# A change to a kernel

A Trainium2 kernel in Tile for eight cores. Each change is traced through the code before it is run; then its result is given, and at the end why.

## The inputs

From the reference program:

~~~python
kernel_name = 'mk_sandwich_d1_jaxref_r4_60825c'
~~~

The reference program's inputs, by name, type and shape, before any split over the cores:

~~~text
L0_attn_hidden_states: bfloat16 [4, 1024, 512]
L0_attn_Wq: bfloat16 [2048, 512]
L0_attn_bq: bfloat16 [2048]
L0_attn_Wk: bfloat16 [512, 512]
L0_attn_bk: bfloat16 [512]
L0_attn_Wv: bfloat16 [512, 512]
L0_attn_bv: bfloat16 [512]
L0_attn_Wo: bfloat16 [512, 2048]
L0_ffn_gate_w: bfloat16 [32, 512]
L0_ffn_bias_corr: bfloat16 [32]
L0_ffn_up_w: bfloat16 [32, 256, 512]
L0_ffn_down_w: bfloat16 [32, 512, 256]
L0_ffn_shared_up_w: bfloat16 [1024, 512]
L0_ffn_shared_down_w: bfloat16 [512, 1024]
~~~

## The kernel

This version passes the check below.

~~~python
import contextlib
import numpy as np
import concourse.bass as bass
import concourse.tile as tile
from concourse import mybir
from concourse.libnrt import PhysicalAddress, get_dma_mask_from_physical, logical_to_physical_core_id
F = mybir.dt.float32
B = mybir.dt.bfloat16
U32 = mybir.dt.uint32
A = mybir.AluOpType
AF = mybir.ActivationFunctionType
X = mybir.AxisListType.X
PSUM = bass.MemoryType.PSUM
POOL = mybir.EngineType.Pool
GROUPS = [list(range(8))]
PAD = -(2.0 ** 99)
HIT = -(2.0 ** 100)
def input_shard_spec():
    c8 = ("core_a", "core_b", "hbm")
    return {
        "L0_attn_hidden_states": (("core_a", "core_b"), "hbm", None),
        "L0_attn_Wq": (c8, None),
        "L0_attn_Wk": (c8, None),
        "L0_attn_Wv": (c8, None),
        "L0_attn_Wo": (None, c8),
        "L0_ffn_up_w": (c8, None, None),
        "L0_ffn_down_w": (c8, None, None),
        "L0_ffn_shared_up_w": (c8, None),
        "L0_ffn_shared_down_w": (None, c8),
    }
def _phys(arm, rank):
    return logical_to_physical_core_id(arm.logical - arm.logical % 8 + rank)
def _mask(arm, src, dst):
    return get_dma_mask_from_physical(_phys(arm, src), _phys(arm, dst))
def _send(cc, arm, dst_rank, out_ap, in_ap, sem, **kw):
    pa = PhysicalAddress.from_phys(_phys(arm, dst_rank))
    cc.remote_dma(out_ap, in_ap, remote_sem=sem, pid=pa.pnc, routing_id=pa.rid,
                  dma_engine_mask=_mask(arm, arm.logical % 8, dst_rank), **kw)
def _constants():
    p = np.arange(128)
    e, rt = p // 32, p % 32
    c = {}
    c["ident"] = np.eye(128)
    c["tri"] = (p[:, None] <= p[None, :])
    same = e[:, None] == e[None, :]
    c["pre"] = same & (rt[:, None] < rt[None, :])
    c["inc"] = same & (rt[:, None] <= rt[None, :])
    c["iota"] = np.tile(np.arange(256)[None, :], (128, 1))
    c["row"] = 128 * rt[:, None]
    cb = np.concatenate([np.asarray(v, np.float32) for v in c.values()], 1)
    cols, off = {}, 0
    for k, v in c.items():
        cols[k] = (off, v.shape[1])
        off += v.shape[1]
    f = {}
    f["slot"] = p[:, None] + 128 * np.arange(2)[None, :]
    f["trash"] = 3968.0 + p[:, None] + 128 * (np.arange(8)[None, :] % 2)
    cf = np.concatenate([np.asarray(v, np.float32) for v in f.values()], 1)
    off = 0
    for k, v in f.items():
        cols[k] = (off, v.shape[1])
        off += v.shape[1]
    return cb, cf, cols
def kernel(tc, ins, outs):
    import ml_dtypes
    nc = tc.nc
    V = nc.vector
    i = {k[3:]: v[tuple(slice(None) for _ in v.shape)] for k, v in ins.items()}
    out = outs[0][:, :, :]
    xin = i["attn_hidden_states"]
    cb_, cf_, ccol = _constants()
    ctb = nc.inline_tensor(cb_.astype(ml_dtypes.bfloat16), name="ctb")
    ctf = nc.inline_tensor(cf_, name="ctf")
    xg = nc.dram_tensor("xg", [4096, 512], B)
    dense = nc.dram_tensor("dense", [4096 + 256, 512], B)
    with contextlib.ExitStack() as st:
        sb = st.enter_context(tc.tile_pool(name="sb", bufs=1))
        wk = st.enter_context(tc.tile_pool(name="wk", bufs=2))
        ps = st.enter_context(tc.tile_pool(name="ps", bufs=1, space=PSUM))
        def trp():
            return ps.tile([128, 8, 128], B, name="tr", tag="mm", bufs=4)
        def mmp(shape):
            return ps.tile(shape, F, name="mm", tag="mm", bufs=4)
        def pair(which):
            return ps.tile([128, 2, 512], F, name="pr" + which, tag="pr" + which)
        def after(dma, ins):
            tc.add_manual_dep(dma.ins, ins.ins.name,
                              mybir.DependencyInfo(mybir.DependencyClass.Sync, mybir.DependencyReason.DATA),
                              reason="the send takes the DMA engines first")
        def transpose8(blocks, dst, eng):
            tp = trp()
            for n, b_ in enumerate(blocks):
                nc.tensor.transpose(tp[:, n, :], b_, ident)
            n = len(blocks)
            if eng == "a":
                nc.scalar.copy(dst, tp[:, 0:n, :])
            else:
                V.tensor_copy(dst, tp[:, 0:n, :])
        nc.scalar.preload_act_table_set("natural_log_exp_and_others")
        x = sb.tile([128, 4, 512], B, name="x")
        cst = sb.tile([128, cb_.shape[1]], B, name="cst")
        csf = sb.tile([128, cf_.shape[1]], F, name="csf")
        early = sb.tile([128, 16384], B, name="early", tag="FIN")
        def part_of(o, cnt, pat=None, **kw):
            ap = early[:, o:o + cnt]
            return ap.rearrange(pat, **kw) if pat else ap
        xnT = part_of(0, 2048, "p (a f) -> p a f", a=4)
        wkvn = part_of(2048, 1024, "p (n f) -> p n f", n=2)
        wkvs = part_of(3072, 512)
        wkv = part_of(6144, 4096, "p (r f) -> p r f", r=8)
        wqs = part_of(10240, 1024)
        won = part_of(11264, 1024, "p (a f) -> p a f", a=4)
        sun = part_of(12288, 512)
        sdn = part_of(12800, 512, "p (a f) -> p a f", a=4)
        wqn = part_of(13312, 1024, "p (a f) -> p a f", a=2)
        xT = part_of(14336, 2048, "p (t a f) -> p t a f", t=4, a=4)
        eun = sb.tile([128, 4, 2, 512], B, name="eun", tag="HS")
        edn = sb.tile([128, 4, 4, 256], B, name="edn", tag="YE")
        ld = nc.sync.dma_start
        la = nc.scalar.dma_start
        ld(out=cst[:, 0:128], in_=ctb[:, 0:128])
        for n, name in enumerate(("attn_Wk", "attn_Wv")):
            la(out=wkvn[0:64, n, :], in_=i[name])
        for t in range(4):
            ld(out=x[:, t, :], in_=xin[0, t * 128:(t + 1) * 128, :])
        ld(out=wqn, in_=i["attn_Wq"].rearrange("(h p) c -> p h c", p=128))
        gwn = sb.tile([32, 512], B, name="gwn")
        la(out=gwn[:], in_=i["ffn_gate_w"])
        brow = sb.tile([2, 1024], B, name="brow")
        V.memset(brow[:, 0:512], 1.0)
        bqn = sb.tile([16, 128], B, name="bqn")
        gbr = sb.tile([1, 32], B, name="gbr")
        nc.gpsimd.dma_start(out=brow[0:1, 0:512], in_=i["attn_bk"].unsqueeze(0))
        nc.gpsimd.dma_start(out=brow[0:1, 512:1024], in_=i["attn_bv"].unsqueeze(0))
        ld(out=won, in_=i["attn_Wo"].rearrange("(o p) e -> p o e", p=128))
        ld(out=sun, in_=i["ffn_shared_up_w"])
        ld(out=sdn, in_=i["ffn_shared_down_w"].rearrange("(o p) e -> p o e", p=128))
        nc.gpsimd.dma_start(out=bqn[:], in_=i["attn_bq"].rearrange("(h d) -> h d", d=128))
        nc.gpsimd.dma_start(out=gbr[:], in_=i["ffn_bias_corr"].unsqueeze(0))
        ld(out=cst[:, 128:], in_=ctb[:, 128:])
        ld(out=csf[:], in_=ctf[:])
        zero = sb.tile([128, 544], B, name="zero")
        nc.gpsimd.memset(zero[:], 0.0)
        def C(name):
            o, n = ccol[name]
            return (csf if name in ("slot", "trash") else cst)[:, o:o + n]
        ident = C("ident")
        iota = C("iota")
        ones = sb.tile([128, 128], B, name="ones")
        V.memset(ones[:], 1.0)
        wu = sb.tile([128, 512], B, name="wu")
        V.memset(wu[:], 0.0)
        def const(v, name):
            t_ = sb.tile([128, 1], F, name=name)
            V.memset(t_[:], v)
            return t_
        eps5, eps6, neg1, one = const(1e-5, "eps5"), const(1e-6, "eps6"), const(-1.0, "neg1"), const(1.0, "one")
        def ln_stats(src, name, mv=None):
            s6 = wk.tile([128, 6], F, name=name + "6", tag="s6")
            V.bn_stats(s6[:], src)
            if mv is None:
                mv = wk.tile([128, 2], F, name=name + "mv", tag="mv")[:]
            V.bn_aggr(mv, s6[:])
            rs = wk.tile([128, 1], F, name=name + "rs", tag="rs", bufs=4)
            nc.scalar.activation(rs[:], mv[:, 1:2], AF.Ln, bias=eps5[:])
            nc.scalar.activation(rs[:], rs[:], AF.Exp, scale=-0.5)
            return mv, rs
        st.enter_context(tc.manual_schedule(engines={mybir.EngineType.PE, mybir.EngineType.Activation, mybir.EngineType.DVE, POOL}))
        xn = sb.tile([128, 4, 512], B, name="xn", tag="N")
        mvx = sb.tile([128, 4, 2], F, name="mvx")
        big = sb.tile([128, 16384], B, name="big", tag="BIG")
        sqT = big[:, 0:8192].rearrange("p (h f) -> p h f", h=16)
        wqT = big[:, 8192:16384].rearrange("p (h c f) -> p h c f", h=16, c=4)
        wqd = big[:, 8192:16384].rearrange("p (r f) -> p r f", r=8)
        def xn_turn(t, eng):
            transpose8([xn[:, t, cc * 128:cc * 128 + 128] for cc in range(4)], xnT[:, :, t * 128:t * 128 + 128], eng)
        tp = trp()
        for n in range(2):
            for cc in range(4):
                nc.tensor.transpose(tp[:, n * 4 + cc, 0:64], wkvn[0:64, n, cc * 128:cc * 128 + 128], ident[0:64, 0:64])
        nc.scalar.copy(wkvs.rearrange("p (a f) -> p a f", a=8), tp[:, :, 0:64])
        def warm(n):
            wp = pair("n")
            for _ in range(n):
                nc.tensor.matmul(wp[:, 0, :], lhsT=ones[:], rhs=wu[:], start=True, stop=True)
        warm(4)
        with tc.collective(replica_groups=GROUPS, shared_outs=[wkv], sems=1, stream="wkv") as cc_:
            (s0,) = cc_.sems
            inc = cc_.remote_dma_broadcast_einops(wkv, wkvs, remote_sem=s0, repeat="R p f -> S p R f")
            cc_.wait_inc(s0, inc, acquire=[wkv])
        def ln1(t):
            _, rs = ln_stats(x[:, t, :], f"l1{t}", mvx[:, t, :])
            return lambda: V.tensor_scalar(xn[:, t, :], x[:, t, :], mvx[:, t, 0:1], rs[:], A.subtract, A.mult)
        turn = [ln1(0), ln1(1)]
        turn[0]()
        turn[1]()
        transpose8([wqn[:, h, cc * 128:cc * 128 + 128] for h in range(2) for cc in range(4)],
                   wqs.rearrange("p (h f) -> p h f", f=128), "a")
        with tc.collective(replica_groups=GROUPS, shared_outs=[wqd], sems=1, stream="wq") as cc_:
            (s0,) = cc_.sems
            inc = cc_.remote_dma_broadcast_einops(wqd, wqs, remote_sem=s0, repeat="R p f -> S p R f")
            wq_sent = cc_.last_trigger
            cc_.wait_inc(s0, inc, acquire=[wqd])
        after(ld(out=eun[:], in_=i["ffn_up_w"].rearrange("e (h p) d -> p e h d", p=128)), wq_sent)
        after(ld(out=edn[:], in_=i["ffn_down_w"].rearrange("e (o p) h -> p e o h", p=128)), wq_sent)
        turn = [ln1(2), ln1(3)]
        turn[0]()
        turn[1]()
        xn_turn(0, "a")
        xn_turn(1, "a")
        gwp = trp()
        for cc in range(4):
            nc.tensor.transpose(gwp[:, cc, 0:32], gwn[:, cc * 128:cc * 128 + 128], ident[0:32, 0:32])
        gwT = sb.tile([128, 4, 32], B, name="gwT")
        V.tensor_copy(gwT[:], gwp[:, 0:4, 0:32])
        bvp = mmp([128, 512])
        nc.tensor.matmul(bvp[:], lhsT=ones[0:1, :], rhs=brow[0:1, 512:1024], start=True, stop=True)
        bvb = sb.tile([128, 4, 128], F, name="bvb")
        nc.scalar.copy(bvb[:].rearrange("p g e -> p (g e)"), bvp[:])
        bqp = trp()
        nc.tensor.transpose(bqp[:, 0, 0:16], bqn[:], ident[0:16, 0:16])
        bq = sb.tile([128, 16], F, name="bq")
        bq1 = sb.tile([128, 16], F, name="bq1")
        V.tensor_copy(bq[:], bqp[:, 0, 0:16])
        V.tensor_scalar(bq1[:], bq[:], 1.0, None, A.add)
        warm(2)
        xn_turn(2, "a")
        xn_turn(3, "v")
        wonp = sb.tile([128, 2, 4, 128], B, name="wonp")
        for a in range(2):
            for hh in range(2):
                for c in range(2):
                    nc.gpsimd.tensor_copy(wonp[:, a, :, 64 * c + 32 * hh:64 * c + 32 * hh + 32],
                                          won[:, :, 128 * hh + 64 * a + 32 * c:128 * hh + 64 * a + 32 * c + 32])
        def wkvT(n, cc):
            return wkv[:, :, n * 256 + cc * 64:n * 256 + cc * 64 + 64]
        sk = sb.tile([128, 4, 512], B, name="sk", tag="S")
        vx = sb.tile([128, 4, 4, 129], B, name="vx", tag="T")
        nc.gpsimd.memset(vx[:, :, :, 128:129], 1.0)
        for t in range(4):
            kp = mmp([128, 512])
            for cc in range(4):
                nc.tensor.matmul(kp[:], lhsT=xnT[:, cc, t * 128:t * 128 + 128], rhs=wkvT(0, cc), start=cc == 0, stop=False)
            nc.tensor.matmul(kp[:], lhsT=ones[0:2, :], rhs=brow[:, 0:512], start=False, stop=True)
            ek = wk.tile([128, 512], B, name="ek", tag="em")
            nc.scalar.activation(ek[:], kp[:], AF.Exp, bias=neg1[:])
            V.scalar_tensor_tensor(out=sk[:, t, :], in0=ek[:], scalar=1.0, in1=kp[:], op0=A.min, op1=A.max)
            vp = mmp([128, 512])
            for cc in range(4):
                nc.tensor.matmul(vp[:], lhsT=xnT[:, cc, t * 128:t * 128 + 128], rhs=wkvT(1, cc), start=cc == 0, stop=cc == 3)
            V.tensor_tensor(vx[:, t, :, 0:128], vp[:].rearrange("p (g e) -> p g e", g=4), bvb[:], A.add)
        def woT(h):
            return wst[:, h // 2, (h % 2) * 512:(h % 2) * 512 + 512]
        def wg(h):
            return wst[:, h // 2, 1024 + (h % 2) * 64:1024 + (h % 2) * 64 + 64]
        def suT(hb, cc):
            return sst[:, hb, cc * 128:cc * 128 + 128]
        def sdT(hb):
            return sst[:, hb, 512:1024]
        kv = sb.tile([128, 4, 129], B, name="kv")
        ksb = sb.tile([128, 4, 32], B, name="ksb")
        def qhead(h):
            qp = mmp([128, 512])
            for cc in range(4):
                nc.tensor.matmul(qp[:], lhsT=wqT[:, h, cc, :], rhs=xnT[:, cc, :], start=cc == 0, stop=cc == 3)
            eq = wk.tile([128, 512], B, name="eq", tag="eq", bufs=3)
            nc.scalar.activation(eq[:], qp[:], AF.Exp, bias=bq[:, h:h + 1])
            em = wk.tile([128, 512], B, name="em", tag="em")
            V.tensor_scalar(em[:], eq[:], 1.0, None, A.min)
            V.scalar_tensor_tensor(out=sqT[:, h, :], in0=qp[:], scalar=bq1[:, h:h + 1], in1=em[:], op0=A.add, op1=A.max)
        rr = {}
        def norm(j):
            np_ = pair("n")[:, 0, :]
            for q4 in range(4):
                nc.tensor.matmul(np_[32 * q4:32 * q4 + 32, :], lhsT=ksb[:, j // 2, :], rhs=sqT[:, 2 * j + q4 % 2, :],
                                 start=True, stop=True, tile_position=(0, 32 * q4))
            r = rr[j] = wk.tile([128, 512], F, name="r", tag="r")
            nc.scalar.activation(r[:], np_, AF.Ln, bias=eps6[:])
            nc.scalar.activation(r[:], r[:], AF.Exp, scale=-1.0)
        def attend(j):
            ap_ = pair("a")
            for a in range(2):
                for q4 in range(4):
                    c0 = 64 * a + 32 * (q4 // 2)
                    nc.tensor.matmul(ap_[32 * q4:32 * q4 + 32, a, :], lhsT=kv[:, j // 2, c0:c0 + 32], rhs=sqT[:, 2 * j + q4 % 2, :],
                                     start=True, stop=True, tile_position=(0, 32 * q4))
            V.tensor_tensor(sqT[:, 2 * j:2 * j + 2, :], ap_[:], rr[j][:].unsqueeze(1).broadcast_to([128, 2, 512]), A.mult)
        zps = {}
        def proj(t, heads=range(16)):
            if t not in zps:
                zps[t] = (mmp([128, 512])[:], mmp([128, 64])[:]) if t == 0 else (lambda q: (q[:, 0, :], q[:, 1, 0:64]))(pair("na"[t % 2]))
            z, lz = zps[t]
            for h in heads:
                at = sqT[:, h, t * 128:t * 128 + 128]
                nc.tensor.matmul(z, lhsT=at, rhs=woT(h), start=h == 0, stop=h == 15)
                nc.tensor.matmul(lz, lhsT=at, rhs=wg(h), start=h == 0, stop=h == 15)
        gbg = sb.tile([128, 2, 32], F, name="gbg")
        gb, ngs = gbg[:, 0, :], gbg[:, 1, :]
        lx = sb.tile([128, 4, 32], F, name="lx")
        def gate_terms():
            gbp = mmp([128, 2, 32])
            nc.tensor.matmul(gbp[:, 0, :], lhsT=ones[0:1, :], rhs=gbr[:], start=True, stop=True)
            for cc in range(4):
                nc.tensor.matmul(gbp[:, 1, :], lhsT=ones[:], rhs=gwT[:, cc, :], start=cc == 0, stop=cc == 3)
            V.tensor_copy(gb, gbp[:, 0, :])
            V.tensor_scalar(ngs, gbp[:, 1, :], -1.0, None, A.mult)
            lxp = mmp([128, 4, 32])
            for t in range(4):
                for cc in range(4):
                    nc.tensor.matmul(lxp[:, t, :], lhsT=xT[:, t, cc, :], rhs=gwT[:, cc, :], start=cc == 0, stop=cc == 3)
            V.tensor_copy(lx[:], lxp[:])
        qhead(0)
        qhead(1)
        kvs = sb.tile([128, 516], B, name="kvs")
        for g2 in range(2):
            kvp = mmp([128, 2, 129])
            for gg in range(2):
                g = g2 * 2 + gg
                for t in range(4):
                    nc.tensor.matmul(kvp[:, gg, :], lhsT=sk[:, t, g * 128:g * 128 + 128], rhs=vx[:, t, g, :], start=t == 0, stop=t == 3)
            if g2:
                V.tensor_copy(kvs[:, g2 * 258:g2 * 258 + 258], kvp[:].rearrange("p g e -> p (g e)"))
            else:
                nc.scalar.copy(kvs[:, g2 * 258:g2 * 258 + 258], kvp[:].rearrange("p g e -> p (g e)"))
        kvr = sb.tile([128, 516], B, name="kvr")
        with tc.collective(replica_groups=GROUPS, shared_outs=[kvr[:]], sems=1, stream="kv") as cc_:
            (s0,) = cc_.sems
            for arm in tc.SwitchCoreId([POOL], n=128):
                r_ = arm.logical % 8
                _send(cc_, arm, r_ ^ 1, kvr[:], kvs[:], s0)
                cc_.wait_inc(s0, _mask(arm, r_ ^ 1, r_).bit_count(), acquire=[kvr[:]])
        wst = sb.tile([128, 8, 1152], B, name="wst", tag="WO")
        sst = sb.tile([128, 8, 1024], B, name="sst")
        wos = sb.tile([128, 1152], B, name="wos")
        sos = sb.tile([128, 1024], B, name="sos")
        transpose8([wonp[:, h, ob, :] for h in range(2) for ob in range(4)],
                   wos[:, 0:1024].rearrange("p (h f) -> p h f", f=128), "v")
        transpose8([sun[:, cc * 128:cc * 128 + 128] for cc in range(4)] + [sdn[:, ob, :] for ob in range(4)],
                   sos[:].rearrange("p (h f) -> p h f", f=128), "a")
        wgp = mmp([128, 2, 32])
        for h in range(2):
            for ob in range(4):
                nc.tensor.matmul(wgp[:, h, :], lhsT=wonp[:, h, ob, :], rhs=gwT[:, ob, :], start=ob == 0, stop=ob == 3)
        wgo = wos[:, 1024:1152].rearrange("p (h a f) -> p h a f", h=2, a=2)
        V.tensor_copy(wgo[:, :, 0, :], wgp[:])
        V.tensor_tensor(wgo[:, :, 1, :], wgp[:], wgo[:, :, 0, :], A.subtract)
        with tc.collective(replica_groups=GROUPS, shared_outs=[wst[:]], sems=1, stream="wo") as cc_:
            (s0,) = cc_.sems
            inc = cc_.remote_dma_broadcast_einops(wst[:], wos[:], remote_sem=s0, repeat="R p f -> S p R f")
            cc_.wait_inc(s0, inc, acquire=[wst[:]])
        with tc.collective(replica_groups=GROUPS, shared_outs=[sst[:]], sems=1, stream="sh") as cc_:
            (s0,) = cc_.sems
            inc = cc_.remote_dma_broadcast_einops(sst[:], sos[:], remote_sem=s0, repeat="R p f -> S p R f")
            wo_sent = cc_.last_trigger
            cc_.wait_inc(s0, inc, acquire=[sst[:]])
        dflat = dense[:, :].rearrange("(a b) c -> a (b c)", b=34).rearrange("a (n f) -> a n f", n=32)
        for n in range(4):
            after(ld(out=dflat[:, 8 * n:8 * n + 8, :], in_=zero[:].unsqueeze(1).broadcast_to([128, 8, 544])), wo_sent)
        for j in range(8):
            if j == 1:
                V.tensor_tensor(kv[:].rearrange("p g e -> p (g e)"), kvs[:], kvr[:], A.add)
                V.tensor_copy(ksb[:], kv[:, :, 128:129].broadcast_to([128, 4, 32]))
            if j > 0:
                qhead(2 * j)
                qhead(2 * j + 1)
            if j > 1:
                attend(j - 2)
            if j > 0:
                norm(j - 1)
        for t in (0, 2):
            transpose8([x[:, t + k, cc * 128:cc * 128 + 128] for k in range(2) for cc in range(4)],
                       xT[:, t:t + 2].rearrange("p t a f -> p (t a) f"), "a")
        proj(0, range(0, 4))
        attend(6)
        norm(7)
        gate_terms()
        proj(0, range(4, 10))
        attend(7)
        proj(0, range(10, 14))
        x1 = sb.tile([128, 4, 512], F, name="x1")
        x1n = sb.tile([128, 4, 512], B, name="x1n", tag="S")
        x1T = sb.tile([128, 4, 512], B, name="x1T", tag="T")
        mall = sb.tile([128, 32, 4], B, name="mall")
        wall = sb.tile([128, 32, 4], B, name="wall")
        gsp = sb.tile([128, 4, 12], F, name="gsp")
        mkp = sb.tile([128, 4, 36], F, name="mkp")
        m8 = sb.tile([128, 2, 4, 8], F, name="m8")
        nc.gpsimd.memset(gsp[:], PAD)
        nc.gpsimd.memset(mkp[:], PAD)
        nc.gpsimd.memset(mkp[:, :, 32:33], HIT)
        scp = sb.tile([128, 4, 33], F, name="scp")
        nc.gpsimd.memset(scp[:, :, 32:33], 1e-20)
        cs = sb.tile([128, 4], F, name="cs")
        xgp = xg[:, :].rearrange("(r t p) c -> t r p c", r=8, t=4)
        def norms(t):
            zp, lz = zps[t]
            u = x1[:, t, :]
            s6 = wk.tile([128, 6], F, name=f"s6{t}", tag="s6")
            V.bn_stats(s6[:], zp)
            yield
            mv = wk.tile([128, 2], F, name=f"mv{t}", tag="mva")
            V.bn_aggr(mv[:], s6[:])
            rs = wk.tile([128, 1], F, name=f"rsa{t}", tag="rsa")
            nc.scalar.activation(rs[:], mv[:, 1:2], AF.Ln, bias=eps5[:])
            nc.scalar.activation(rs[:], rs[:], AF.Exp, scale=-0.5)
            yield
            V.scalar_tensor_tensor(out=u, in0=zp, scalar=rs[:], in1=x[:, t, :], op0=A.mult, op1=A.add)
            V.tensor_tensor(cs[:, t:t + 1], mv[:, 0:1], rs[:], A.mult)
            yield
            nmu = wk.tile([128, 1], F, name="nmu", tag="nmu")
            V.scalar_tensor_tensor(out=nmu[:], in0=cs[:, t:t + 1], scalar=-1.0, in1=mvx[:, t, 0:1], op0=A.mult, op1=A.subtract)
            sq = wk.tile([128, 512], B, name="sq", tag="eq", bufs=3)
            rs2 = wk.tile([128, 1], F, name=f"rsb{t}", tag="rsb")
            nc.scalar.activation(sq[:], u, AF.Square, bias=nmu[:], accum_out=rs2[:])
            nc.scalar.activation(rs2[:], rs2[:], AF.Ln, scale=1.0 / 512, bias=eps5[:])
            nc.scalar.activation(rs2[:], rs2[:], AF.Exp, scale=-0.5)
            lg = wk.tile([128, 32], F, name="lg", tag="lg")
            V.scalar_tensor_tensor(out=lg[:], in0=lz[:, 0:32], scalar=rs[:], in1=lx[:, t, :], op0=A.mult, op1=A.add)
            yield
            V.scalar_tensor_tensor(out=lg[:], in0=lz[:, 32:64], scalar=rs[:], in1=lg[:], op0=A.mult, op1=A.add)
            yield
            V.scalar_tensor_tensor(out=lg[:], in0=ngs, scalar=nmu[:], in1=lg[:], op0=A.mult, op1=A.subtract)
            sc = scp[:, t, 0:32]
            nc.scalar.activation(sc, lg[:], AF.Exp, scale=rs2[:])
            nc.scalar.activation(sc, sc, AF.Ln, bias=one[:])
            nc.scalar.activation(sc, sc, AF.Exp, scale=-1.0)
            yield
            nr = wk.tile([128, 1], F, name="nr", tag="nr")
            V.tensor_tensor(nr[:], nmu[:], rs2[:], A.mult)
            nc.scalar.activation(x1n[:, t, :], u, AF.Identity, scale=rs2[:], bias=nr[:])
            yield
        def route(t0):
            tt = slice(t0, t0 + 2)
            sc = scp[:, tt, 0:32]
            scc = wk.tile([128, 2, 32], F, name="scc", tag="scc")
            V.tensor_tensor(scc[:], sc, gb.unsqueeze(1).broadcast_to([128, 2, 32]), A.add)
            yield
            v4 = scc[:].rearrange("p t (g k) -> p (t g) k", k=4)
            mx = wk.tile([128, 16, 2], F, name="mx", tag="mx")
            sm = wk.tile([128, 16, 2], F, name="sm", tag="sm")
            V.tensor_tensor(mx[:], v4[:, :, 0:2], v4[:, :, 2:4], A.max)
            V.tensor_tensor(sm[:], v4[:, :, 0:2], v4[:, :, 2:4], A.add)
            yield
            ga = wk.tile([128, 16], F, name="ga", tag="ga")
            gm = wk.tile([128, 16], F, name="gm", tag="gm")
            V.tensor_tensor(ga[:], mx[:, :, 0], mx[:, :, 1], A.add)
            V.tensor_tensor(gm[:], sm[:, :, 0], sm[:, :, 1], A.max)
            yield
            V.tensor_tensor(gsp[:, tt, 0:8], ga[:].rearrange("p (t g) -> p t g", g=8), gm[:].rearrange("p (t g) -> p t g", g=8), A.max)
            yield
            for t in (t0, t0 + 1):
                V.max(m8[:, 0, t, :], gsp[:, t, :])
            yield
            V.memset(m8[:, 0, tt, 4:8], PAD)
            yield
            gr = wk.tile([128, 2, 12], F, name="gr", tag="gr")
            for t in (t0, t0 + 1):
                V.match_replace(gr[:, t - t0, :], m8[:, 0, t, :], gsp[:, t, :], HIT)
            yield
            for t in (t0, t0 + 1):
                V.scalar_tensor_tensor(out=mkp[:, t, 0:32].rearrange("p (g k) -> p g k", k=4),
                                       in0=gr[:, t - t0, 0:8].unsqueeze(2).broadcast_to([128, 8, 4]), scalar=HIT,
                                       in1=v4[:, 8 * (t - t0):8 * (t - t0) + 8], op0=A.is_equal, op1=A.mult)
            yield
            for t in (t0, t0 + 1):
                V.max(m8[:, 1, t, :], mkp[:, t, :])
            yield
            V.memset(m8[:, 1, tt, 4:8], PAD)
            yield
            mr = wk.tile([128, 2, 36], F, name="mr", tag="mr")
            for t in (t0, t0 + 1):
                V.match_replace(mr[:, t - t0, :], m8[:, 1, t, :], mkp[:, t, :], HIT)
            yield
            w = wk.tile([128, 2, 33], F, name="w", tag="w")
            ss = wk.tile([128, 2, 2], F, name="ss", tag="ss")
            for t in (t0, t0 + 1):
                V.scalar_tensor_tensor(out=w[:, t - t0, :], in0=mr[:, t - t0, 0:33], scalar=HIT, in1=scp[:, t, :],
                                       op0=A.is_equal, op1=A.mult, accum_out=ss[:, t - t0, 0:1])
            V.tensor_scalar(mall[:, :, tt], mr[:, :, 0:32].rearrange("p t e -> p e t"), HIT, None, A.is_equal)
            yield
            V.reciprocal(ss[:, :, 1], ss[:, :, 0])
            yield
            V.scalar_tensor_tensor(out=wall[:, :, tt].rearrange("p e t -> p t e"), in0=w[:, :, 0:32], scalar=2.5,
                                   in1=ss[:, :, 1:2].broadcast_to([128, 2, 32]), op0=A.mult, op1=A.mult)
            yield
        def together(*gens):
            gens = list(gens)
            while gens:
                for g in list(gens):
                    if next(g, gens) is gens:
                        gens.remove(g)
        def zipped(first, second):
            for _ in first:
                next(second, None)
        def spread(cc_, a):
            inc = cc_.remote_dma_broadcast_einops(xgp[a], x1n[:, a, :], remote_sem=cc_.sems[a], repeat="R p f -> S R p f", exact_deps=True)
            cc_.wait_inc(cc_.sems[a], inc, acquire=[xgp[a]])
        euT = sb.tile([128, 4, 2, 4, 128], B, name="euT")
        edT = sb.tile([128, 4, 2, 512], B, name="edT")
        xx = sb.tile([128, 8192], B, name="xx", tag="WO")
        xe = xx[:, 0:4096].rearrange("p (s f) -> p s f", s=8)
        xeT = xx[:, 4096:8192].rearrange("p (e c f) -> p e c f", e=4, c=4)
        hs = sb.tile([128, 8, 512], B, name="hs")
        def blocks(n, bank=None):
            e = n // 2
            tp = ps.tile([128, 8, 128], B, name="tr" + bank, tag="pr" + bank) if bank else trp()
            if n % 2 == 0:
                src = [eun[:, e, hb, cc * 128:cc * 128 + 128] for hb in range(2) for cc in range(4)]
                dst = euT[:, e, :, :, :].rearrange("p h c f -> p (h c) f")
            else:
                src = [edn[:, e, ob, hb * 128:hb * 128 + 128] for hb in range(2) for ob in range(4)]
                dst = edT[:, e, :, :].rearrange("p h (o f) -> p (h o) f", f=128)
            for k, b_ in enumerate(src):
                nc.tensor.transpose(tp[:, k, :], b_, ident)
            return lambda: nc.scalar.copy(dst, tp[:])
        def x1_turn(t, k):
            tp = trp()
            for c8 in range(4 * k):
                nc.tensor.transpose(tp[:, c8, :], x1n[:, t + c8 // 4, c8 % 4 * 128:c8 % 4 * 128 + 128], ident)
            return lambda: nc.scalar.copy(x1T[:, :, t * 128:(t + k) * 128].rearrange("p c (t f) -> p t c f", t=k),
                                          tp[:, 0:4 * k, :].rearrange("p (t c) f -> p t c f", t=k))
        def squared_relu(dst, h, half=False):
            rl = wk.tile([128, 256 if half else 512], B, name="rl", tag="em")
            nc.scalar.activation(rl[:], h, AF.Relu)
            V.scalar_tensor_tensor(out=dst, in0=h, scalar=0.0, in1=rl[:], op0=A.max, op1=A.mult)
        def share_up(hb, on_act=False, between=None):
            up = mmp([128, 512])
            for cc in range(4):
                if cc == 2 and between:
                    between()
                nc.tensor.matmul(up[:], lhsT=suT(hb, cc), rhs=x1T[:, cc, :], start=cc == 0, stop=cc == 3)
            def done():
                if on_act:
                    rl = wk.tile([128, 512], F, name="rl2", tag="r")
                    nc.scalar.activation(rl[:], up[:], AF.Relu)
                    nc.scalar.activation(hs[:, hb, :], rl[:], AF.Square)
                else:
                    squared_relu(hs[:, hb, :], up[:])
            return done
        with tc.collective(replica_groups=GROUPS, shared_outs=[xg[:, :]], sems=4, stream="xg") as cc_:
            proj(0, range(14, 16))
            proj(1)
            together(norms(0))
            spread(cc_, 0)
            proj(2)
            together(norms(1))
            spread(cc_, 1)
            r01 = route(0)
            proj(3)
            zipped(norms(2), r01)
            spread(cc_, 2)
            cp_ = [blocks(0)]
            early_turns = [x1_turn(0, 2), x1_turn(2, 1)]
            cp_.append(blocks(1))
            for k, _ in enumerate(norms(3)):
                next(r01, None)
                if k == 1:
                    for done in early_turns:
                        done()
            spread(cc_, 3)
            x1_turn(3, 1)()
        cp_ += [blocks(2, "n"), blocks(3, "a")]
        r23 = route(2)
        for done in cp_:
            done()
        together(r01, r23)
        cwp = mmp([128, 2, 128])
        nc.tensor.matmul(cwp[:, 0, :], lhsT=mall[:].rearrange("p e t -> p (e t)"), rhs=C("tri"), start=True, stop=True)
        nc.tensor.matmul(cwp[:, 1, :], lhsT=wall[:].rearrange("p e t -> p (e t)"), rhs=ident, start=True, stop=True)
        cw = sb.tile([128, 2, 128], B, name="cw")
        V.tensor_copy(cw[:], cwp[:])
        win = sb.tile([128, 2, 128], B, name="win")
        with tc.collective(replica_groups=GROUPS, shared_outs=[win[:]], sems=1, stream="wt") as cc_:
            (s0,) = cc_.sems
            inc = cc_.remote_dma_broadcast_einops(win[:].rearrange("p a f -> p (a f)"), cw[:].rearrange("p a f -> p (a f)"), remote_sem=s0,
                                                  rearrange="R (S e t) f -> S (e R t) f", sizes=dict(e=4, t=4))
            cc_.wait_inc(s0, inc, acquire=[win[:]])
        sup = share_up(0, True)
        cin, wsl = win[:, 0, :], win[:, 1, :]
        cpp = mmp([128, 2])
        nc.tensor.matmul(cpp[:, 0:1], lhsT=C("pre"), rhs=cin[:, 127:128], start=True, stop=True)
        nc.tensor.matmul(cpp[:, 1:2], lhsT=C("inc"), rhs=cin[:, 127:128], start=True, stop=True)
        cpi = sb.tile([128, 2], F, name="cpi")
        V.tensor_copy(cpi[:], cpp[:])
        oa = sb.tile([128, 256], B, name="oa")
        oh = sb.tile([128, 256], B, name="oh")
        cpb = sb.tile([128, 128], B, name="cpb")
        nc.scalar.activation(cpb[:], ones[:], AF.Copy, scale=cpi[:, 0:1])
        V.tensor_scalar(oa[:], iota, cpi[:, 1:2], None, A.is_ge)
        V.scalar_tensor_tensor(out=oh[:], in0=iota, scalar=cpi[:, 0:1], in1=oa[:], op0=A.is_ge, op1=A.subtract)
        sup()
        blocks(4, "n")()
        il = sb.tile([128, 8], F, name="il")
        gidx = sb.tile([128, 8], U32, name="gidx")
        def ohs(s):
            e, hf = s // 2, s % 2
            return oh[32 * e:32 * e + 32, hf * 128:hf * 128 + 128], slice(32 * e, 32 * e + 32)
        part = sb.tile([128, 4, 8, 512], B, name="part", tag="BIG")
        dv = dense[0:4096, :].rearrange("(s t p) c -> t s p c", s=8, t=4)
        fin = early[:].rearrange("p (r f) -> p r f", r=8)
        rs_block = contextlib.ExitStack()
        rs = rs_block.enter_context(tc.collective(replica_groups=GROUPS, shared_outs=[part[:], fin[:, 1:8, :]], sems=11, stream="rs"))
        for e in range(4):
            if e == 1:
                cp_ = [blocks(5, "a")]
            if e == 2:
                sup = share_up(1, True)
                cp_[0]()
                sup()
            gp = mmp([128, 2, 129])
            for hf in range(2):
                l_, pr = ohs(2 * e + hf)
                tp_ = (pr.start, 0)
                nc.tensor.matmul(gp[:, hf, 0:128], lhsT=l_, rhs=cin[pr, :], start=True, stop=False, tile_position=tp_)
                nc.tensor.matmul(gp[:, hf, 0:128], lhsT=l_, rhs=cpb[pr, :], start=False, stop=True, tile_position=tp_)
                nc.tensor.matmul(gp[:, hf, 128:129], lhsT=l_, rhs=C("row")[pr, :], start=True, stop=True, tile_position=tp_)
            for hf in range(2):
                s = 2 * e + hf
                j1 = wk.tile([128, 128], B, name="j1", tag="j1")
                V.tensor_scalar(j1[:], gp[:, hf, 0:128], C("slot")[:, hf:hf + 1], 0.0, A.is_le, A.add, accum_out=il[:, s:s + 1])
            s2 = slice(2 * e, 2 * e + 2)
            V.tensor_tensor(gidx[:, s2], il[:, s2], gp[:, :, 128], A.add)
            for s in (2 * e, 2 * e + 1):
                nc.gpsimd.indirect_dma_start(out=xe[:, s, :], out_offset=None, in_=xg[:, :],
                                             in_offset=bass.IndirectOffsetOnAxis(ap=gidx[:, s:s + 1], axis=0))
        blocks(6, "n")()
        blocks(7, "a")()
        gqs = [pair("n"), pair("a")]
        def gq(s):
            return gqs[s // 4][:, s // 2 % 2, s % 2 * 128:s % 2 * 128 + 128]
        for s in range(8):
            l_, pr = ohs(s)
            nc.tensor.matmul(gq(s), lhsT=l_, rhs=wsl[pr, :], start=True, stop=True, tile_position=(pr.start, 0))
        ws = sb.tile([128, 8], F, name="ws")
        inv = sb.tile([128, 8], F, name="inv")
        sidx = sb.tile([128, 8], U32, name="sidx")
        def weights(e):
            for s in (2 * e, 2 * e + 1):
                j2 = wk.tile([128, 128], F, name="j2", tag="j2")
                V.scalar_tensor_tensor(out=j2[:], in0=iota[:, 0:128], scalar=il[:, s:s + 1], in1=gq(s), op0=A.is_equal, op1=A.mult, accum_out=ws[:, s:s + 1])
        ht = sb.tile([128, 4, 2, 256], B, name="ht", tag="N")
        ye = sb.tile([128, 8, 512], B, name="ye", tag="YE")
        def fetch(e):
            for hf in range(2):
                transpose8([xe[:, e * 2 + hf, cc * 128:cc * 128 + 128] for cc in range(4)],
                           xeT[:, e, :, hf * 128:hf * 128 + 128], "va"[hf])
        def up_e(e):
            hps = [mmp([128, 256])[:] for _ in range(2)] if e == 0 else [None, None]
            if e:
                hp = mmp([128, 2, 256])
                hps = [hp[:, hb, :] for hb in range(2)]
            for hb in range(2):
                for cc in range(4):
                    nc.tensor.matmul(hps[hb], lhsT=euT[:, e, hb, cc, :], rhs=xeT[:, e, cc, :], start=cc == 0, stop=cc == 3)
            if e:
                squared_relu(ht[:, e, :, :].rearrange("p h f -> p (h f)"), hp[:].rearrange("p h f -> p (h f)"))
            else:
                for hb in range(2):
                    squared_relu(ht[:, e, hb, :], hps[hb], True)
        def down_e(e):
            if e == 0:
                yps = [mmp([128, 512])[:] for _ in range(2)]
            else:
                yp = pair("na"[e % 2])
                yps = [yp[:, hf, :] for hf in range(2)]
            first = None
            for hf in range(2):
                for hb in range(2):
                    nc.tensor.matmul(yps[hf], lhsT=ht[:, e, hb, hf * 128:hf * 128 + 128], rhs=edT[:, e, hb, :], start=hb == 0, stop=hb == 1)
            for hf in range(2):
                s = e * 2 + hf
                if hf:
                    V.tensor_scalar(ye[:, s, :], yps[hf], ws[:, s:s + 1], None, A.mult)
                else:
                    nc.scalar.activation(ye[:, s, :], yps[hf], AF.Copy, scale=ws[:, s:s + 1])
                sc_ = nc.gpsimd.indirect_dma_start(out=dense[:, :], out_offset=bass.IndirectOffsetOnAxis(ap=sidx[:, s:s + 1], axis=0),
                                                   in_=ye[:, s, :], in_offset=None, compute_op=A.add)
                if hf:
                    tc.declare_no_dep(sc_.ins, first.ins, reason="the two halves of an expert hold different tokens")
                first = sc_
        sup2 = share_up(2)
        fetch(0)
        weights(0)
        V.tensor_scalar(inv[:], il[:], 128.0, None, A.is_ge)
        V.tensor_tensor(inv[:], inv[:], C("trash"), A.mult)
        V.tensor_tensor(sidx[:], inv[:], gidx[:], A.add)
        up_e(0)
        fetch(1)
        down_e(0)
        sup2()
        up_e(1)
        for e in range(1, 4):
            weights(e)
        sup = share_up(3)
        fetch(2)
        down_e(1)
        sup()
        up_e(2)
        sup = share_up(4)
        fetch(3)
        down_e(2)
        sup()
        up_e(3)
        sup = share_up(5)
        down_e(3)
        sup()
        for hb in range(6, 8):
            share_up(hb)()
        sps = []
        def share_down(t):
            sps.append(mmp([128, 512])[:])
            for hb in range(8):
                nc.tensor.matmul(sps[t], lhsT=hs[:, hb, t * 128:t * 128 + 128], rhs=sdT(hb), start=hb == 0, stop=False)
        for t in range(3):
            share_down(t)
        def piece(a):
            inc = rs.remote_dma_broadcast_einops(part[:, a], dv[a], remote_sem=rs.sems[a], rearrange="R S p f -> S p R f", local_sem=rs.sems[8])
            rs.wait_inc(rs.sems[a], inc, acquire=[part[:, a]])
        for a in range(3):
            piece(a)
        ov = out.rearrange("b s c -> (b s) c").rearrange("(r t p) c -> t p r c", t=4, p=128)
        def give(arm, t, done):
            cols = slice(t * 512, t * 512 + 512)
            _send(rs, arm, 0, fin[:, arm.logical % 8, cols], fin[:, 0, cols], rs.sems[4 + t], local_sem=done)
        for t in range(4):
            if t == 1:
                share_down(3)
            sp = sps[t]
            for r_ in range(8):
                nc.tensor.matmul(sp, lhsT=ident, rhs=part[:, t, r_, :], start=False, stop=r_ == 7)
            mv, rsf = ln_stats(sp, f"l4{t}")
            nm = wk.tile([128, 1], F, name="nm", tag="nm")
            V.tensor_tensor(nm[:], mv[:, 0:1], rsf[:], A.mult)
            zz = wk.tile([128, 512], F, name="zz", tag="r")
            V.scalar_tensor_tensor(out=zz[:], in0=sp, scalar=rsf[:], in1=x1[:, t, :], op0=A.mult, op1=A.add)
            V.scalar_tensor_tensor(out=nm[:], in0=nm[:], scalar=-1.0, in1=cs[:, t:t + 1], op0=A.mult, op1=A.subtract)
            cols = slice(t * 512, t * 512 + 512)
            nc.scalar.activation(fin[:, 0, cols], zz[:], AF.Identity, bias=nm[:])
            if t == 0:
                for arm in tc.SwitchCoreId([POOL], n=128):
                    if arm.logical % 8:
                        give(arm, 0, rs.sems[9])
                piece(3)
        for arm in tc.SwitchCoreId([POOL], n=128):
            r_ = arm.logical % 8
            if r_:
                for t in range(1, 4):
                    give(arm, t, rs.sems[10])
                n = _mask(arm, r_, 0).bit_count()
                rs.wait_inc(rs.sems[9], n, acquire_for_writing=[fin[:, 0, 0:512]], block_collective=True)
                rs.wait_inc(rs.sems[10], 3 * n, acquire_for_writing=[fin[:, 0, 512:2048]], block_collective=True)
            else:
                rs.wait_entry_barrier(synchronizes=[fin[:, 1:8, :]])
                for t in range(4):
                    rs.wait_inc(rs.sems[4 + t], sum(_mask(arm, k, 0).bit_count() for k in range(1, 8)), acquire=[fin[:, 1:8, t * 512:t * 512 + 512]])
        for arm in tc.SwitchCoreId([mybir.EngineType.SP], n=128):
            if arm.logical % 8 == 0:
                for t in range(4):
                    nc.sync.dma_start(out=ov[t], in_=fin[:, :, t * 512:t * 512 + 512])
        rs.wait_inc(rs.sems[8], 4 * nc.gpsimd.remote_dma_broadcast_local_sem_inc, acquire_for_writing=[dense[:, :]], block_collective=True)
        rs_block.close()
~~~

## The check

Each version is built for the chip and then run in the instruction-level simulator with its race detector on. The run must end, and the outputs must be finite and agree with the reference within bounds. A version can fail by a data race, a semaphore race, a deadlock, NaN or inf, wrong values, a read of memory that it has not written, or a refusal by the build. The simulator fills memory that was never written with NaN and refuses most reads of bytes that still belong to an earlier tile. Tile gives a tile its slot at its first write; tiles of one tag take their slots in the order in which the code first writes them, while other ready work may be reordered; a deadlock over slots is found when the kernel is built. The race detector takes semaphore waits and drains, with what follows from them, as order. Queue order serves between TensorE's matmuls and transposes, except in the row-tile case below; on another engine it does not order a compute instruction's write after an earlier compute instruction's read, whatever the distance. It also counts as data races, when nothing orders them, two engines on one PSUM bank and 32-partition quadrant, reads included; two matmuls from different row tiles of one tiling mode into one bank and quadrant; and two Pool instructions in which different Q7 cores both read or both write the same 16 partitions, the cores being counted from each operand's start partition. A wait on an engine's compute instruction covers its earlier compute instructions. Most reads of SBUF or PSUM bytes last written under another tensor's name are refused, padding included.

## Change 1, to the kernel above

~~~diff
--- before.py
+++ after.py
@@ -623,8 +623,6 @@
             for s in (2 * e, 2 * e + 1):
                 nc.gpsimd.indirect_dma_start(out=xe[:, s, :], out_offset=None, in_=xg[:, :],
                                              in_offset=bass.IndirectOffsetOnAxis(ap=gidx[:, s:s + 1], axis=0))
-        blocks(6, "n")()
-        blocks(7, "a")()
         gqs = [pair("n"), pair("a")]
         def gq(s):
             return gqs[s // 4][:, s // 2 % 2, s % 2 * 128:s % 2 * 128 + 128]
@@ -678,19 +676,22 @@
                 if hf:
                     tc.declare_no_dep(sc_.ins, first.ins, reason="the two halves of an expert hold different tokens")
                 first = sc_
-        sup2 = share_up(2)
-        fetch(0)
+        share_up(2, True)()
         weights(0)
         V.tensor_scalar(inv[:], il[:], 128.0, None, A.is_ge)
         V.tensor_tensor(inv[:], inv[:], C("trash"), A.mult)
         V.tensor_tensor(sidx[:], inv[:], gidx[:], A.add)
+        fetch(0)
+        weights(1)
+        weights(2)
         up_e(0)
         fetch(1)
+        cp_ = [blocks(6)]
         down_e(0)
-        sup2()
+        cp_[0]()
         up_e(1)
-        for e in range(1, 4):
-            weights(e)
+        blocks(7)()
+        weights(3)
         sup = share_up(3)
         fetch(2)
         down_e(1)
~~~

### Trace

1. The hunks, in order.
- Hunk 1 removes `blocks(6, "n")()` and `blocks(7, "a")()`, which stood before `gqs = [pair("n"), pair("a")]`. They touched tags `prn` and `pra`, tiles `eun` and `edn` (reads), and `euT[:, 3]` and `edT[:, 3]` (writes).
- Hunk 2a: `share_up(2)`, with its late `sup2()`, becomes `share_up(2, True)()`. It touches one `mm` tile, `rl2` of tag `r`, and `hs[:, 2]`.
- Hunk 2b: `fetch(0)` moves behind `weights(0)` and the `sidx` arithmetic. `weights(1)` and `weights(2)` move before `up_e(0)`, and `weights(3)` goes after `up_e(1)`. Touched: the `gqs` tiles, `ws`, `j2`.
- Hunk 2c: `cp_ = [blocks(6)]` goes before `down_e(0)` and its copy `cp_[0]()` after it. Touched: an `mm` tile, `eun[:, 3]`, `euT[:, 3]`.
- Hunk 2d: `blocks(7)()` goes after `up_e(1)`. Touched: an `mm` tile, `edn[:, 3]`, `edT[:, 3]`.

2. Hunk 1, banks. `prn` and `pra` have the pool default `bufs=1`, two banks each, and `mm` has four one-bank slots: 4 + 4 = 8 banks. With the two blocks gone, `pair("n")` follows the `blocks(4, "n")` tile and `pair("a")` the `blocks(5, "a")` tile. Both of those are copied out, by `blocks(4, "n")()` and by `cp_[0]()` at `e == 2`. The `gqs` tiles can therefore take their slots. This closes.

3. Hunk 2a. With `on_act` set, `done` does `nc.scalar.activation(rl[:], up[:], AF.Relu)` and then `AF.Square` into `hs[:, 2, :]`. `rl` is fp32 [128, 512] under tag `r`, the same shape as the earlier `r` and `rl2` tiles, as for hb = 0 and 1. Is its earlier `mm` tile a burden? It is consumed at once, so its slot comes back sooner than with the late `sup2()`. Closed.

4. Hunk 2b, the `gqs` lifetimes. `gq(s)` takes `gqs[s // 4]`: weights(0) and weights(1) read s = 0..3 in `prn`, while weights(2) and weights(3) read s = 4..7 in `pra`. `down_e(1)` takes `pair("na"[1])`, which is `pra`, and `down_e(2)` takes `prn`. In the new order `weights(3)` comes before `down_e(1)`, so on DVE the last reader of `pra` precedes the next user. Are `ws` columns ready? `down_e(0)` needs `ws[:, 0:2]` from weights(0), and `down_e(1)` needs `ws[:, 2:4]` from weights(1); both are earlier. `down_e(2)` and `down_e(3)` come after weights(2) and weights(3). Closed.

5. Hunks 2c and 2d, data order. For n = 6, e = 3 and `dst = euT[:, 3, ...]`, first read by `up_e(3)`, well after `cp_[0]()`. For n = 7, `dst = edT[:, 3]`, first read by `down_e(3)`, after `blocks(7)()`. The operands are those of the removed calls: bf16 transposes into a bf16 tile, [128, 8, 128] at 2 bytes, 2 KiB, one bank. Written before read, and legal.

6. What happens to the sources of these transposes, which now are read later? `eun` has tag `HS`; the later `hs` tile carries no tag argument and so uses its own name `hs`. No other tile with tag `HS` appears, so a late read of `eun` harms nothing. `edn` is declared as `edn = sb.tile([128, 4, 4, 256], B, name="edn", tag="YE")`, and `ye = sb.tile([128, 8, 512], B, name="ye", tag="YE")` shares that tag. The pool is `tc.tile_pool(name="sb", bufs=1)`, so `YE` has one slot: 4·4·256·2 = 8192 bytes per partition, and 8·512·2 = 8192.

7. When does `ye` need the slot? At its first write, in `down_e(0)`: `nc.scalar.activation(ye[:, s, :], yps[hf], AF.Copy, scale=ws[:, s:s + 1])` with s = 0. The slot is free only after every accessor of `edn` has finished. The odd block counts read it: n = 1, 3, 5 earlier, and n = 7 through `edn[:, 3, ob, ...]`. Formerly `blocks(7, "a")()` stood before `down_e(0)`. Now its transposes stand after `down_e(0)` and `up_e(1)` in the code.

8. Can the PE reach `blocks(7)` while ScalarE waits at `ye[:, 0]`? The kernel enters `tc.manual_schedule` with PE, Activation, DVE and Pool, which are therefore taken in code order here. The PE must pass `down_e(0)` (`yps[0]`, `yps[1]`), then `up_e(1)` (`hp`), then the 8 transposes of n = 7. The transposes need an `mm` tile, so the four slots have to be counted.

9. The `mm` tiles by first write:
- `share_up(2)`: consumed at once.
- `fetch(0)`: two tiles, copied out by DVE and ScalarE.
- `up_e(0)`: two tiles, consumed by `squared_relu`.
- `fetch(1)`: two tiles, copied out.
- `blocks(6)`: one tile, held until `cp_[0]()`.
- `down_e(0)`: two tiles, held until the writes of `ye[:, 0]` and `ye[:, 1]`.
- `up_e(1)`: one tile `hp`, held until its `squared_relu`.
- `blocks(7)`: one tile.

Everything through `fetch(1)` can be released without `ye`. From there `blocks(6)`, `yps[0]`, `yps[1]` and `hp` occupy all four slots.

10. Can any of the four be released before `blocks(7)` runs?
- `yps[0]` is read by the ScalarE write of `ye[:, 0]`, which waits for `edn`.
- `yps[1]` is read by `V.tensor_scalar(ye[:, s, :], ...)`, which needs the same tile's slot.
- The `blocks(6)` tile is read by `nc.scalar.copy(dst, tp[:])` in `cp_[0]()`, behind `ye[:, 0]` on ScalarE. ScalarE (Activation) is one of the engines that `tc.manual_schedule` lists, taken in code order as in step 8, so this copy cannot overtake.
- `hp` is read by `nc.scalar.activation(rl[:], h, AF.Relu)` in `up_e(1)`, also behind it on ScalarE, and by the DVE operation that needs `rl`.

None can be released. The cycle is: `ye[:, 0]` waits for `edn`, `edn` for the n = 7 transposes, those for an `mm` slot, and every `mm` slot for ScalarE or DVE work at or behind a `ye` write.

11. Could a spare slot break it? Even with a fifth `mm` tile the n = 7 transposes would have to be issued ahead of the `ye` allocation they release; with four there is no such room. Nor would the earlier readers of `edn` help: a slot belongs to the whole tile, not to `edn[:, 0]`. The pool Pool-queue scatters in `down_e(0)` only add further waiters on `ye`.

12. Correction to step 11's last sentence: it means the GpSimd `indirect_dma_start` scatters that read `ye[:, s, :]`. The finding is unaffected.

13. Weighing. Steps 2 to 5 close: banks, weights, and destination reads are in order. The fault is the late read of `edn` against the first write of `ye` in the one-slot tag `YE`, compounded by the four `mm` slots. It follows from the code order on every schedule, and since slots are assigned at build, it should be met there, before any simulated value or race. The forecast is a deadlock over tile slots.

Verdict before the run: it deadlocks (chance of passing: 3 in 100).

### Result

The version deadlocked.

~~~text
concourse.bass_interp.DeadlockException: Deadlock detected!
Tile ye_1562 (needed by I-1641, InstActivation from kernel.py::673) is waiting for a slot of tag 'YE' of pool 'sb' (bufs=1); all of that tag's slots are held by edn_109.
Tile tr_1662 (needed by I-1663, InstMatmult from kernel.py::514) is waiting for a slot of tag 'mm' of pool 'ps' (bufs=4); all of that tag's slots are held by mm_1635, mm_1636, mm_1650, tr_1626.
If the tiles on a line above must be live at the same time, raise bufs= for their tag or give some of them another tag.
Core 0, ins I-1644, InstDMACopy from kernel.py::674 deadlocked waiting for instruction I-1641, InstActivation from kernel.py::673 to complete in instruction I-1644
Core 0, ins I-1647, InstRegisterMove from kernel.py::674 deadlocked waiting for instruction I-1644, InstDMACopy from kernel.py::674 to start in instruction I-1647
Core 0, ins I-1648, InstDMACopy from kernel.py::674 deadlocked waiting for instruction I-1645, InstTensorScalarPtr from kernel.py::671 to complete in instruction I-1648
Core 0, ins I-1648, InstDMACopy from kernel.py::674 deadlocked waiting for instruction I-1647, InstRegisterMove from kernel.py::674 to start in instruction I-1648
Core 0, ins I-1649, InstTensorCopy from kernel.py::515 deadlocked waiting for instruction I-1641, InstActivation from kernel.py::673 to start in instruction I-1649
Core 0, ins I-1660, InstActivation from kernel.py::524 deadlocked waiting for instruction I-1649, InstTensorCopy from kernel.py::515 to start in instruction I-1660
Core 0, ins I-1661, InstTensorScalarPtr from kernel.py::525 deadlocked waiting for instruction I-1660, InstActivation from kernel.py::524 to complete in instruction I-1661
Core 0, ins I-1661, InstTensorScalarPtr from kernel.py::525 deadlocked waiting for instruction I-1645, InstTensorScalarPtr from kernel.py::671 to start in instruction I-1661
[cut]
~~~

## Trying a fix

Steps 6 to 10 found this fault: I-1641 writes ye_1562, whose YE slot edn_109 holds; I-1663 is a transpose of blocks(7) into tr_1662. The mm holders are yps[0] and yps[1] (mm_1635, mm_1636), hp (mm_1650) and the blocks(6) tile (tr_1626).

~~~diff
--- before.py
+++ after.py
@@ -687,9 +687,9 @@
         up_e(0)
         fetch(1)
-        cp_ = [blocks(6)]
+        cp_ = [blocks(6), blocks(7)]
         down_e(0)
         cp_[0]()
         up_e(1)
-        blocks(7)()
+        cp_[1]()
         weights(3)
         sup = share_up(3)
~~~

All readers of edn now precede down_e(0) on the PE, so ye can take the YE slot. The two block tiles and two yps fill the four mm slots, but ye[:, 0] and ye[:, 1] then run and free both yps without waiting for hp, which can take the first slot freed. Both copies precede the readers of euT[:, 3] and edT[:, 3]. The risk left is a race or slot wait in the moved weights calls that the deadlock hid; the recount finds none. Chance of passing: 92 in 100.

The patched version passed the check.

The pass confirms that putting the n = 7 transposes before `down_e(0)` ends the deadlock; matching the four `mm` holders to code lines stays inferred from their numbers and code order, and the patched version was not run on a chip. The patch cures the fault for the check. It gives up the late place of these transposes and holds a second `mm` slot across `down_e(0)` and `up_e(1)`. The earlier call `blocks(7, "a")()` before `gqs` is another place.

## Why change 1 failed

By the check's stated rule, a tile takes its slot at its first write, and tag `YE` in pool `sb` has one. So every read of `edn` has to be able to run without anything that waits for `ye`, including the PSUM slot the reader itself needs. Before the change, `blocks(7, "a")()` stood ahead of `down_e(0)`, so neither its transposes nor its `pra` slot waited for anything at or behind a `ye` write.

On a chip. The build stops while the instructions are being ordered, so no program exists and nothing reaches a chip.

The trace in hindsight. The cause is right, and steps 6 to 10 decided it. Step 11 is false where it says "Even with a fifth `mm` tile the n = 7 transposes would have to be issued ahead of the `ye` allocation they release". The transposes do not touch `ye`, and the printed lines show I-1663 waiting for an `mm` slot and nothing else, so a fifth would let the transposes run and free `edn` (not run). The `mm` shortage is thus a necessary link. Step 8 took code order from the name `manual_schedule`, whose rules are not printed; the message, where I-1649 waits for I-1641 to start, fits it. The patched version leaves the four `mm` slots as they are and passes, with the transposes ahead of the `yps`. The trace named no second fault, and the run showed none.

To carry over. When a change moves the last reader of a tile past the first write of another tile on the same one-slot tag, follow what that reader itself needs, here a free `mm` slot, and check whether any holder of it waits on that write.
